# Order of the V evacuation and the exponentials inside one Scalar-engine slot of a hand-synchronised attention + FP8 FFN kernel

A Trainium2 kernel in raw Bass, reviewed for correctness before it was run.

## The reference

~~~python
import numpy as np
import jax
import jax.numpy as jnp
def _softmax(x, axis=-1):
    return jax.nn.softmax(x, axis=axis)
def _gelu(x):
    return jax.nn.gelu(x, approximate=True)
def _silu(x):
    return jax.nn.silu(x)
def _sigmoid(x):
    return jax.nn.sigmoid(x)
def _layernorm(x, axis=-1, eps=1e-05):
    m = jnp.mean(x, axis=axis, keepdims=True)
    v = jnp.var(x, axis=axis, keepdims=True)
    return (x - m) / jnp.sqrt(v + eps)
def _scatter_add(tgt, idx, src, axis=0):
    return tgt.at[idx].add(src)
def _segment_sum(src, seg, n):
    return jax.ops.segment_sum(src, seg, n)
kernel_name = 'mk_prb_d1_jaxref_r4_eef77a'
def setup_inputs(seed: int=0):
    np.random.seed(seed)
    _w = jnp.asarray
    def _L0_attn_setup():
        import jax, jax.numpy as jnp
        import numpy as np
        B, T, D, H = (2, 512, 256, 16)
        DH = D // H
        ROPE_BASE = 10000.0
        def _rope(Xh, cos, sin):
            x0 = Xh[..., 0::2]
            x1 = Xh[..., 1::2]
            r0 = cos * x0 - sin * x1
            r1 = sin * x0 + cos * x1
            return jnp.stack((r0, r1), axis=-1).reshape(Xh.shape)
        key = jax.random.key(seed)
        ks = jax.random.split(key, 5)
        s = 1.0 / np.sqrt(D)
        return {'X': jax.random.normal(ks[0], (B, T, D), dtype=jnp.float32), 'W_q': jax.random.normal(ks[1], (D, D), dtype=jnp.float32) * s, 'W_k': jax.random.normal(ks[2], (D, D), dtype=jnp.float32) * s, 'W_v': jax.random.normal(ks[3], (D, D), dtype=jnp.float32) * s, 'W_o': jax.random.normal(ks[4], (D, D), dtype=jnp.float32) * s}
    _L0_attn_in = _L0_attn_setup()
    def _L0_ffn_setup():
        import jax, jax.numpy as jnp
        import numpy as np
        FP8_E4M3_MAX = 448.0
        def fake_quant_fp8(t):
            amax = jnp.max(jnp.abs(t))
            scale = FP8_E4M3_MAX / jnp.maximum(amax, 1e-12)
            q = (t * scale).astype(jnp.float8_e4m3fn).astype(jnp.float32)
            return q / scale
        key = jax.random.key(seed)
        k1, k2, k3 = jax.random.split(key, 3)
        d_in, d_out = (256, 256)
        x = jax.random.normal(k1, (4, 2048, d_in), dtype=jnp.float32)
        weight = jax.random.normal(k2, (d_out, d_in), dtype=jnp.float32) * (1.0 / np.sqrt(d_in))
        bias = jax.random.normal(k3, (d_out,), dtype=jnp.float32) * 0.01
        return {'x': x, 'weight': weight, 'bias': bias}
    _L0_ffn_in = _L0_ffn_setup()
    _d = {'L0_attn_X': _L0_attn_in['X'], 'L0_attn_W_q': _L0_attn_in['W_q'], 'L0_attn_W_k': _L0_attn_in['W_k'], 'L0_attn_W_v': _L0_attn_in['W_v'], 'L0_attn_W_o': _L0_attn_in['W_o'], 'L0_ffn_weight': _L0_ffn_in['weight'], 'L0_ffn_bias': _L0_ffn_in['bias']}
    _x0 = _d['L0_attn_X']
    _d['L0_attn_X'] = jax.random.normal(jax.random.fold_in(jax.random.key(seed), 1), (8, 512, 256), dtype=_x0.dtype)
    del _x0
    return _d
def reference(L0_attn_X, L0_attn_W_q, L0_attn_W_k, L0_attn_W_v, L0_attn_W_o, L0_ffn_weight, L0_ffn_bias):
    def _L0_attn_ref(X, W_q, W_k, W_v, W_o):
        import jax, jax.numpy as jnp
        import numpy as np
        B, T, D, H = (2, 512, 256, 16)
        DH = D // H
        ROPE_BASE = 10000.0
        def _rope(Xh, cos, sin):
            x0 = Xh[..., 0::2]
            x1 = Xh[..., 1::2]
            r0 = cos * x0 - sin * x1
            r1 = sin * x0 + cos * x1
            return jnp.stack((r0, r1), axis=-1).reshape(Xh.shape)
        b, t, d = X.shape
        Q = X @ W_q.T
        K = X @ W_k.T
        V = X @ W_v.T
        Qh = Q.reshape(b, t, H, DH).transpose(0, 2, 1, 3)
        Kh = K.reshape(b, t, H, DH).transpose(0, 2, 1, 3)
        Vh = V.reshape(b, t, H, DH).transpose(0, 2, 1, 3)
        theta = ROPE_BASE ** (-2.0 * jnp.arange(DH // 2, dtype=jnp.float32) / DH)
        pos = jnp.arange(t, dtype=jnp.float32)
        angles = pos[:, None] * theta[None, :]
        cos = jnp.cos(angles).astype(Qh.dtype)
        sin = jnp.sin(angles).astype(Qh.dtype)
        Qr = _rope(Qh, cos, sin)
        Kr = _rope(Kh, cos, sin)
        scores = jnp.einsum('bhqd,bhkd->bhqk', Qr, Kr) * DH ** (-0.5)
        causal = jnp.triu(jnp.ones((t, t), dtype=bool), 1)
        neg = jnp.finfo(scores.dtype).min
        scores = jnp.where(causal[None, None], neg, scores)
        pattern = jax.nn.softmax(scores, axis=-1)
        heads = jnp.einsum('bhqk,bhkd->bhqd', pattern, Vh)
        out = heads.transpose(0, 2, 1, 3).reshape(b, t, d)
        return out @ W_o.T
    def _L0_ffn_ref(x, weight, bias):
        import jax, jax.numpy as jnp
        import numpy as np
        FP8_E4M3_MAX = 448.0
        def fake_quant_fp8(t):
            amax = jnp.max(jnp.abs(t))
            scale = FP8_E4M3_MAX / jnp.maximum(amax, 1e-12)
            q = (t * scale).astype(jnp.float8_e4m3fn).astype(jnp.float32)
            return q / scale
        xq = fake_quant_fp8(x)
        wq = fake_quant_fp8(weight)
        return jnp.einsum('bsd,od->bso', xq, wq) + bias
    x = L0_attn_X
    xn = _layernorm(x, axis=-1)
    x = x + _L0_attn_ref(xn, L0_attn_W_q, L0_attn_W_k, L0_attn_W_v, L0_attn_W_o) + _L0_ffn_ref(xn, L0_ffn_weight, L0_ffn_bias)
    return x
_drawn_inputs = setup_inputs
def setup_inputs(seed=0):
    import zlib
    import numpy as np
    out = dict(_drawn_inputs(seed))
    spreads = {}
    factors = {'L0_ffn_bias': 8.0}
    for name, (base, spread) in spreads.items():
        noise = np.random.default_rng([zlib.crc32(name.encode()), seed]).standard_normal(out[name].shape)
        drawn = base * np.exp(spread * noise) if base else spread * noise
        out[name] = jnp.asarray(drawn.astype(out[name].dtype))
    for name, factor in factors.items():
        out[name] = (out[name] * factor).astype(out[name].dtype)
    return out
~~~

## The kernel before

This version deadlocked:

~~~text
DeadlockException: Deadlock detected!
simulate(): machine quiescent with 7 timeline(s) still parked — deadlock:
  core 0 I-129: parked on SemWait { wait: SyncWait { sync_type: semaphore, id: 166, ant_name: Some("shift_done"), wait_mode: sem_ge_imm, wait_value: Some(5), wait_reg: None }, receive_overhead_ns: 0 }
  core 0 I-1475: parked on SemWait { wait: SyncWait { sync_type: semaphore, id: 147, ant_name: Some("s_full"), wait_mode: sem_ge_imm, wait_value: Some(52), wait_reg: None }, receive_overhead_ns: 11 }
  core 0 I-3172: parked on SemWait { wait: SyncWait { sync_type: semaphore, id: 146, ant_name: Some("st_full"), wait_mode: sem_ge_imm, wait_value: Some(32), wait_reg: None }, receive_overhead_ns: 8 }
  core 0 I-3174: parked on DeviceAcquire { device: Engine { engine: Activation, component: WAIT_STAGE }, role: OTHER, parts: DeviceParts { mask: 65535, mode: 0 } }
  core 0 I-3176: parked on DeviceAcquire { device: Engine { engine: Activation, component: WAIT_STAGE }, role: OTHER, parts: DeviceParts { mask: 65535, mode: 0 } }
  core 0 I-4759: parked on SemWait { wait: SyncWait { sync_type: semaphore, id: 159, ant_name: Some("v_copied"), wait_mode: sem_ge_imm, wait_value: Some(4), wait_reg: None }, receive_overhead_ns: 12 }
  core 0 I-507: parked on SemWait { wait: SyncWait { sync_type: semaphore, id: 156, ant_name: Some("exp_done"), wait_mode: sem_ge_imm, wait_value: Some(32), wait_reg: None }, receive_overhead_ns: 8 }
  Core 0: ACT waits for PE, PE waits for ACT.
[cut]
~~~

Parts that the change does not touch are left out, as marked.

~~~python
from contextlib import ExitStack
import numpy as np
import concourse.bass as bass
from concourse import mybir
F32 = mybir.dt.float32
BF16 = mybir.dt.bfloat16
F32R = mybir.dt.float32r
F16 = mybir.dt.float16
U32 = mybir.dt.uint32
ALU = mybir.AluOpType
ACT = mybir.ActivationFunctionType
AX = mybir.AxisListType
P = 128
NB, T, D = 8, 512, 256
H, DH = 16, 16
J = DH // 2
NQ = T // P
NC = D // P
HG = 4
NG = H // HG
SLOTS = 5 * NG
LEAD = 10
PAIR = 2 * T
SCALE = float(DH) ** -0.5
EPS = 1e-5
FP8_MAX = 448.0
NEG = -3.0e38
Q_PARTS = ((0,), (0, 1))
K_PARTS = ((0, 1), (0,))
HALF_STACK = 16 * (len(Q_PARTS) + len(K_PARTS))
ROWS = 3 * DH
HALF, HH = P // 2, H // 2
VW = DH + 1
SHIFT = 2
ONE_EXP, RANGE_EXP = 15, 4
MAX_BANKS = [[(0, 3, 0)], [(0, 0, 0), (0, 2, P)], [(1, 3, 0)], [(1, 0, 0), (1, 2, P)], [(0, 1, 0), (1, 1, 2 * P)]]
BANKS = H // 2 * len(MAX_BANKS)
ITEMS = H * NQ
ITEMS_UP_TO = [sum(len(MAX_BANKS[i % len(MAX_BANKS)]) for i in range(f + 1)) for f in range(BANKS)]
assert BANKS == 2 * SLOTS and ITEMS_UP_TO[-1] == ITEMS
OFFSETS = {("v", 0): -11, ("v", 1): -6, ("mt", 0): -4, ("mt", 1): 1, ("mt", 2): 6, ("mt", 3): 11,
# ... lines 42 to 44 left out
LAST_FINS = {("fin", 0): 31, ("fin", 1): 32, ("fin", 2): 34, ("fin", 3): 35}
SPREAD = [(15, "spread", 0, 0), (17, "spread", 0, 1)]
EARLY = {("qk", 1, 0): -LEAD - 1, ("qk", 1, 1): -LEAD - 1, ("qk", 1, 2): -9, ("qk", 1, 3): -8, ("v", 0, 0): -2, ("v", 0, 1): -1}
CHAIN = {("rotate", 0): -27, ("high", 0): -24, ("low", 0): -23, ("write", 0): -21, ("rotate", 1): -21, ("high", 1): -19,
         ("low", 1): -18, ("write", 1): -16, ("read", 0, 0): -19, ("read", 0, 1): -15, ("read", 1, 0): -12,
         ("read", 1, 1): -7}
EARLY_CHAIN = {("rotate", 0): -10, ("high", 0): -9, ("low", 0): -8, ("write", 0): -7, ("rotate", 1): -7, ("high", 1): -6,
               ("low", 1): -5, ("write", 1): -4, ("read", 0, 0): -5, ("read", 0, 1): -1, ("read", 1, 0): 4,
               ("read", 1, 1): 5}
TURN_SLOT = {2: -10, 3: -8, 4: -7, 5: -6, 6: -4, 7: -3}
FILL = {slot: 6 for slot in range(-LEAD, 0)}
BUSY = {slot: 8 for slot in (0, 2, 4, 5, 7, 20, 22, 25)}
LARGEST_SLOT = (0, 2, 4, 5, 7, 8, 9, 11)
DVE_STATS, ACT_STATS = (0, 1, 2, 3, 6, 7), (4, 5)
# ... lines 59 to 66 left out
SHARED = schedule()
SHARED_BANK = {item[1:]: i % 2 for i, item in enumerate(SHARED)}
FIRST_SLOT, END_SLOT = -LEAD - 1, SLOTS * NB + 3
HALVES = 2 * SLOTS
ST_BANK = [i % 2 for i in range(HALVES)]
ST_BEFORE = [i - 2 for i in range(HALVES)]
def shared_at(slot, *kinds):
    return [item[1:] for item in SHARED if item[0] == slot and item[1] in kinds]
def exponent_slot(slot):
# ... lines 76 to 91 left out
QUANT_STEPS = ("qv", "qe", "qc", "qw", "xq")
# ... lines 93 to 105 left out
def attention_ffn_block(nc, x, wq, wk, wv, wo, wf, bias, cos, sin, out):
    with ExitStack() as ctx:
        def sb(name, shape, dt=F32):
            return ctx.enter_context(nc.sbuf_tensor(name, shape, dt))
        def pb(name, shape):
            return ctx.enter_context(nc.psum_tensor(name, shape, F32))
        def sem(name):
            return ctx.enter_context(nc.semaphore(name))
# ... lines 114 to 187 left out
        m_ps = [pb(f"m_ps{i}", [P, T]) for i in range(2)]
        shared = {item: m_ps[bank] for item, bank in SHARED_BANK.items()}
        first_ps = m_ps + s_ps[0:2]
        tail_o, tail_at = s_ps + m_ps[0:1], m_ps[1:2] + st_ps + [o_ps]
        turn_ps = (st_ps[0], o_ps)
        w_max_ps = st_ps[1]
        qk_dram = nc.dram_tensor("qk_parts", [2, 2, 2, 2, J, H, T], F16, kind="Internal").ap()
# ... lines 195 to 469 left out
        def _(eng):
# ... lines 471 to 498 left out
            def weight_step(s):
# ... lines 500 to 508 left out
                if s == 15:
                    eng.wait_ge(full["spread"], 1)
                    eng.tensor_reduce(amax_r[:, :], shared["spread", 0, 0][0:2, 0:P], AX.X, ALU.max).then_inc(wquant, 1)
                    eng.wait_ge(consts, 6)
                    eng.wait_ge(wquant, 1)
                    eng.tensor_tensor(amax_d[:, :], ident[0:2, 0:2], amax_r[:, 0:1].to_broadcast([2, 2]), ALU.mult)\
                       .then_inc(wquant, 1)
                if s == 17:
                    eng.wait_ge(full["spread"], 2)
                    eng.tensor_scalar(amax_b[:, :], shared["spread", 0, 1][:, 0:2], 1e-12, None, ALU.max)\
                       .then_inc(wquant, 1)
                    eng.wait_ge(wquant, 3)
                    eng.reciprocal(inv[:, :], amax_b[:, :]).then_inc(wquant, 1)
                    eng.tensor_scalar(unscale[:, :], shared["spread", 0, 1][:, 0:2], 1e-12, 1.0 / FP8_MAX, ALU.max, ALU.mult)\
                       .then_inc(wquant, 1)
                    eng.wait_ge(wquant, 5)
# ... lines 525 to 527 left out
                if s == 21:
                    eng.wait_ge(wf_scaled, 1)
                    eng.tensor_scalar(qe[:, 0:nw].bitcast(U32), qv[:, 0:nw].bitcast(U32), 0x7F800000, None,
                                      ALU.bitwise_and).then_inc(qw_exp, 1)
                    eng.wait_ge(qw_exp, 1)
                    eng.tensor_scalar(qe[:, 0:nw], qe[:, 0:nw], 2.0 ** -6, 1.5 * 2.0 ** 20, ALU.max, ALU.mult)\
                       .then_inc(wquant, 1)
            def row_max(n, f):
                pair, m = divmod(f, len(MAX_BANKS))
                at = BANKS * n + f
                eng.wait_ge(s_full, at + 1)
                if f % (BANKS // NG) == 0 and n > 0:
                    eng.wait_ge(full["mt"], NG * (n - 1) + f // (BANKS // NG) + 1)
                eng.sem_inc(max_begun)
                for h, qb, col in MAX_BANKS[m]:
                    e = (2 * pair + h) * NQ + qb
                    w = P * (qb + 1)
                    eng.tensor_tensor_reduce(scratch[:, at % 3, col:col + w], s_ps[at % 3][:, col:col + w],
                                             causal[:, T - w:T], 1.0, NEG, ALU.add, ALU.max,
                                             rowmax[:, e:e + 1]).then_inc(max_done, 1)
            def norm(n, qb, bank):
                o = bank[:, :].rearrange("p (h w) -> p h w", h=H)
                eng.wait_ge(full["o"], 4 * n + qb + 1)
                wait_past(eng, normed, 4 * n + qb)
                eng.reciprocal(rden[:, :, None], o[:, :, DH:DH + 1]).then_inc(recip_done, 1)
                eng.wait_ge(recip_done, 4 * n + qb + 1)
                if qb == 0:
                    wait_past(eng, full["at"], 2 * n)
                eng.tensor_tensor(attn[:, qb, :].rearrange("p (h w) -> p h w", h=H), o[:, :, 0:DH],
                                  rden[:, :, None].to_broadcast([P, H, DH]), ALU.mult).then_inc(normed, 1)
            def finish(n, qb, bank):
                eng.wait_ge(full["fin"], 4 * n + qb + 1)
                if qb == 0:
                    eng.wait_ge(res_done, n + 1)
                eng.scalar_tensor_tensor(out=residual_of(n)[:, qb, :], in0=bank[:, 0:D], scalar=both[:, 0:1],
                                         in1=residual_of(n)[:, qb, :], op0=ALU.mult, op1=ALU.add)\
                   .then_inc(fin_done, 1)
            def split_max(n, g, bank):
                c = NG * n + g
                rows = ITEMS // NG
                eng.wait_ge(full["mt"], c + 1)
                if c > 0:
                    eng.wait_ge(shift_in[(c - 1) % 2], 32 * ((c - 1) // 2 + 1))
                eng.tensor_scalar(shift[:, 0, :], bank[0:rows, 0:P], -2.0 ** -ONE_EXP, None, ALU.mult).then_inc(shift_hi, 1)
                eng.wait_ge(shift_hi, c + 1)
                eng.scalar_tensor_tensor(out=shift[:, 1, :], in0=bank[0:rows, 0:P], scalar=-2.0 ** -ONE_EXP,
                                         in1=shift[:, 0, :], op0=ALU.mult, op1=ALU.subtract)\
                   .then_inc(shift_done, 1)
            def weights_largest():
                eng.wait_ge(w_qk_in, 16 * 2)
                eng.tensor_reduce(w_max[:, :], prob[2][:, :].rearrange("p (w e) -> p w e", w=2), AX.X, ALU.max,
                                  apply_absolute_value=True).then_inc(w_max_done, 1)
                eng.wait_ge(consts, 6)
                eng.wait_ge(w_max_full, 1)
                eng.tensor_reduce(w_max_r[:, :], w_max_ps[0:2, 0:P], AX.X, ALU.max).then_inc(w_max_done, 1)
                eng.wait_ge(w_max_done, 2)
                eng.tensor_scalar(w_max_d[:, :], ident[0:2, 0:2], w_max_r[:, 0:1], None, ALU.mult).then_inc(w_max_done, 1)
            def weights_range():
                eng.wait_ge(w_max_full, 2)
                eng.tensor_scalar(w_exp[:, :].bitcast(U32), w_max_ps[:, 0:2].bitcast(U32), 0x7F800000, None,
                                  ALU.bitwise_and).then_inc(w_max_done, 1)
                eng.wait_ge(w_max_done, 4)
                eng.tensor_scalar(w_exp[:, :], w_exp[:, :], 2.0 ** -60, None, ALU.max).then_inc(w_max_done, 1)
                eng.wait_ge(w_max_done, 5)
                eng.reciprocal(w_inv[:, :], w_exp[:, :]).then_inc(w_max_done, 1)
                eng.tensor_scalar(exp_scale[:, :], w_exp[:, 0:1], w_exp[:, 1:2], SCALE * 4.0 ** -RANGE_EXP, ALU.mult,
                                  ALU.mult).then_inc(w_max_done, 1)
                eng.wait_ge(w_max_done, 6)
                eng.tensor_scalar(qk_scale[:, :], w_inv[:, :], 2.0 ** RANGE_EXP, None, ALU.mult).then_inc(w_max_done, 1)
                eng.wait_ge(w_max_done, 8)
            statistics(0)
            weights_largest()
            statistics(1)
            weights_range()
            eng.wait_ge(cos_in, 16 * 2)
            rope(0, 0, first_ps[0])
            rope(0, 1, first_ps[1])
            rotate(eng, 0, 0)
            rope(0, 2, first_ps[2])
            low(eng, 0, 0)
            rope(0, 3, first_ps[3])
            rotate(eng, 0, 1)
            low(eng, 0, 1)
            statistics(2, 3)
            for slot in range(FIRST_SLOT, END_SLOT):
                at = maximum_slot(slot)
                if at is not None:
                    n, s = at
                    row_max(n, 2 * s)
                    row_max(n, 2 * s + 1)
                if slot in LARGEST_SLOT:
                    largest(LARGEST_SLOT.index(slot))
                weight_step(slot)
                if slot in (-LEAD, -LEAD + 3):
                    statistics(6 if slot == -LEAD else 7)
                for kind, n, k in shared_at(slot, "qk", "o", "fin", "mt"):
                    {"qk": rope, "o": norm, "fin": finish, "mt": split_max}[kind](n, k, shared[kind, n, k])
                for n in quant_at(slot, "qe"):
                    eng.wait_ge(qv_done, n + 1)
                    eng.tensor_scalar(qe[:, :].bitcast(U32), qv[:, :].bitcast(U32), 0x7F800000, None,
                                      ALU.bitwise_and).then_inc(qe_done, 1)
                for n in quant_at(slot, "qc"):
                    eng.wait_ge(qe_done, n + 1)
                    eng.tensor_scalar(qe[:, :], qe[:, :], 2.0 ** -6, 1.5 * 2.0 ** 20, ALU.max, ALU.mult)\
                       .then_inc(qc_done, 1)
            for qb in range(NQ):
                norm(NB - 1, qb, tail_o[qb])
            for qb in range(NQ):
                finish(NB - 1, qb, tail_o[qb])
        @block.scalar
        def _(eng):
            def normalise(n):
                eng.wait_ge(ln_rstd, 2 * n + 2)
                for t in range(NQ):
                    eng.activation(x_of(n)[:, t, :], x_of(n)[:, t, :], ACT.Identity, bias=shift_x[:, n, t:t + 1],
                                   scale=rstd[:, n, t:t + 1]).then_inc(xn_done, 1)
            def add_up(i):
                eng.wait_ge(x_in[ACT_STATS[i]], 16)
                wait_past(eng, ln_sum, NQ * i)
                for t in range(NQ):
                    eng.activation(unread[:, t, :], x_of(ACT_STATS[i])[:, t, :], ACT.Identity, accum_out=sums[:, i, t:t + 1])\
                       .then_inc(ln_sum, 1)
            def add_squares(i):
                eng.wait_ge(ln_mean, i + 1)
                eng.wait_ge(ln_sum, NQ * len(ACT_STATS))
                wait_past(eng, ln_square, NQ * i)
                for t in range(NQ):
                    eng.activation(unread[:, t, :], x_of(ACT_STATS[i])[:, t, :], ACT.Square,
                                   bias=nmean[:, ACT_STATS[i], t:t + 1], accum_out=squares[:, i, t:t + 1])\
                       .then_inc(ln_square, 1)
            def copy_turned(n):
                eng.wait_ge(xn_turned, 2 * n + 2)
                for c in range(NC):
                    eng.copy(xnT[:, n, c, :], turn_ps[c][:, :]).then_inc(xnT_copied, 1)
            def high(n, w):
                wait_past(eng, parts_out[w], 16 * n)
                for a, z in halves(n):
                    eng.wait_ge(rotated[w], 2 * n + z)
                    eng.copy(parts[:, w, 0, a:z, :], rot[:, w, a:z]).then_inc(hi_done[w], z - a)
            def high_x(n):
                eng.wait_ge(xnT_copied, 2 * n + 2)
                wait_past(eng, full["qk"], 4 * n if n > 1 else 0)
                eng.copy(x_parts[:, 0], xnT[:, n]).then_inc(x_high, 1)
            def exp(n, s):
                g, u = divmod(s, 5)
                if n > 0 or g > 0:
                    eng.wait_ge(pv_done, 8 * n + 2 * (g - 1) + (1, 1, 2, 2, 2)[u])
                for half in range(2):
                    eng.wait_ge(st_full, 2 * (SLOTS * n + s) + half + 1)
                    eng.activation(prob[u][:, half * T:(half + 1) * T], st_ps[ST_BANK[2 * s + half]][:, :],
                                   ACT.Exp, scale=exp_scale[:, 0:1]).then_inc(exp_done, 1)
            def copy_v(n, i, bank):
                eng.wait_ge(full["v"], 2 * n + i + 1)
                if i == 0:
                    wait_past(eng, pv_done, 8 * (n - 1))
                eng.copy(v_sb[:, n % 2, 2 * i:2 * i + 2, :, 0:DH],
                         bank[:, :].rearrange("p (k h w) -> p k h w", k=2, h=H)).then_inc(v_copied, 1)
            def copy_heads(n, g):
                eng.wait_ge(pv_done, 8 * n + 2 * (g + 1))
                if g == 0:
                    wait_past(eng, full["o"], 4 * n)
                eng.copy(heads[:, g, :], o_ps[:, :]).then_inc(heads_copied, 1)
            def copy_at(n, i, bank):
                eng.wait_ge(full["at"], 2 * n + i + 1)
                wait_past(eng, full["fin"], 4 * (n - 1) + 2 * i + 2)
                eng.copy(attnT[:, 2 * i:2 * i + 2], bank[:, :].rearrange("p (q c n) -> p q c n", q=2, c=NC))\
                   .then_inc(at_copied, 1)
            def copy_last_at(qb, bank):
                n = NB - 1
                eng.wait_ge(full["at"], 2 * n + qb + 1)
                eng.wait_ge(full["fin"], 4 * n)
                eng.copy(attnT[:, qb], bank[:, 0:D].rearrange("p (c n) -> p c n", c=NC)).then_inc(at_copied, 1)
            nw = NC * D
            normalise(0)
            eng.wait_ge(w_qk_in, 16 * 2)
            for parts_of, raw in zip(w_parts, (wq_sb, wk_sb)):
                eng.copy(parts_of[:, 0], raw).then_inc(w_high, 1)
            copy_turned(0)
            normalise(1)
            add_up(0)
            high(0, 0)
            copy_turned(1)
            add_up(1)
            high(0, 1)
            high_x(1)
            add_squares(0)
            add_squares(1)
            normalise(2)
            normalise(3)
            for slot in range(FIRST_SLOT, END_SLOT):
                if slot == -1:
                    eng.wait_ge(w_split, 2)
                    eng.wait_ge(consts, 9)
                    eng.wait_ge(w_max_done, 8)
                n = batch_at(slot, -34, 2)
                if n is not None:
                    high_x(n)
                n = batch_at(slot, 22)
                if n is not None:
                    copy_heads(n, NG - 1)
                at = exponent_slot(slot)
                if at is not None:
                    exp(*at)
                for n in [n for n, at_slot in TURN_SLOT.items() if at_slot == slot]:
                    copy_turned(n)
                    if n + 2 < NB:
                        normalise(n + 2)
                for n, i in [(n, i) for _, n, i in shared_at(slot - 1, "v")]:
                    copy_v(n, i, shared["v", n, i])
                if slot == 19:
                    eng.wait_ge(wquant, 7)
                    eng.mul(qv[:, 0:nw], wf_sb[:, :, :].rearrange("p c n -> p (c n)"), scale[:, 1:2])\
                       .then_inc(wf_scaled, 1)
                if slot == 20:
                    eng.mul(wo_sb[:, :, :], wo_sb[:, :, :], scale[:, 0:1]).then_inc(wo_scaled, 1)
                    eng.wait_ge(wo_scaled, 1)
                    eng.mul(wo_sb[:, :, :], wo_sb[:, :, :], scale[:, 1:2]).then_inc(wo_scaled, 1)
                for n in quant_at(slot, "qv"):
                    if n == 0:
                        eng.wait_ge(wquant, 10)
                    wait_past(eng, xq_done, n)
                    eng.mul(qv[:, :].rearrange("p (c t) -> p c t", c=NC), xnT[:, n], scale[:, 0:1])\
                       .then_inc(qv_done, 1)
                for n, i in [(n, i) for _, n, i in shared_at(slot, "at")]:
                    copy_at(n, i, shared["at", n, i])
                for g in range(NG - 1):
                    n = batch_at(slot, 5 * g + 7)
                    if n is not None:
                        copy_heads(n, g)
                for w in range(2):
                    n = chain_at(slot, "high", w)
                    if n is not None:
                        high(n, w)
            for qb in range(NQ):
                copy_last_at(qb, tail_at[qb])
        @block.tensor
        def _(eng):
            eng.wait_ge(consts, 6)
            def keep_busy(count, bank=s_ps[2]):
                for _ in range(count):
                    eng.matmul(bank[:, 0:P], ident[:, :], ident[:, :], start=True, stop=True)
            def turn_rows(n):
                eng.wait_ge(xn_done, NQ * (n + 1))
                for c in range(NC):
                    wait_past(eng, xnT_copied, 2 * (n - 1) + c + 1)
                    for t in range(NQ):
                        mm = eng.transpose(turn_ps[c][:, t * P:(t + 1) * P], x_of(n)[:, t, c * P:(c + 1) * P],
                                           ident[:, :])
                    mm.then_inc(xn_turned, 1)
            def project_whole(k):
                if k == 0:
                    eng.wait_ge(w_qk_in, 16 * 2)
                    eng.wait_ge(xnT_copied, 2)
                w = (wq_sb, wk_sb)[k // 2]
                for c in range(NC):
                    mm = eng.matmul(first_ps[k][:, :], w[:, c, k % 2, :], xnT[:, 0, c, :],
                                    start=(c == 0), stop=(c == NC - 1))
                mm.then_inc(full["qk"], 1)
            def project(n, k, bank):
                eng.wait_ge(x_split, n)
                eng.wait_ge(w_split, 2)
                terms = [(wp, xp, c) for wp, xp in ((0, 0), (0, 1), (1, 0)) for c in range(NC)]
                for i, (wp, xp, c) in enumerate(terms):
                    mm = eng.matmul(bank[:, :], w_parts[k // 2][:, wp, c, k % 2, :], x_parts[:, xp, c, :],
                                    start=(i == 0), stop=(i == len(terms) - 1))
                return mm
            def attend(n, s, half, at):
                g, u = divmod(s, 5)
                i, units = 2 * s + half, unit_parts(u, half)
                if at == 0:
                    if u == 0 and half == 0:
                        c = NG * n + g
                        eng.wait_ge(shift_in[c % 2], 32 * (c // 2 + 1))
                    wait_past(eng, exp_done, HALVES * n + ST_BEFORE[i] + 1)
                j, kb, col = units[at]
                h = g * HG + j
                mm = eng.matmul(st_ps[ST_BANK[i]][:, col:col + T - kb * P],
                                k_rows(n, h, ROWS + SHIFT, slice(kb * P, (kb + 1) * P)),
                                q_rows(n, h, ROWS + SHIFT, slice(kb * P, T)), start=True, stop=True)
                if at == len(units) - 1:
                    mm.then_inc(st_full, 1)
            def compare(n, f, at):
                pair, m = divmod(f, len(MAX_BANKS))
                if at == 0:
                    if n == 0 and f in (0, BANKS // NG):
                        eng.wait_ge(first_in[f // (BANKS // NG)], HALF_STACK)
                    elif f % (BANKS // 2) == 0:
                        i = f // (BANKS // 2)
                        eng.wait_ge(stack_in[i], HALF_STACK * (n + i))
                    wait_past(eng, max_done, ITEMS * n + (ITEMS_UP_TO[f - 3] if f >= 3 else ITEMS_UP_TO[f - 3] - ITEMS))
                i, qb, col = MAX_BANKS[m][at]
                h = 2 * pair + i
                mm = eng.matmul(s_ps[(BANKS * n + f) % 3][:, col:col + (qb + 1) * P],
                                q_rows(n, h, ROWS, slice(qb * P, (qb + 1) * P)),
                                k_rows(n, h, ROWS, slice(0, (qb + 1) * P)), start=True, stop=True)
                if at == len(MAX_BANKS[m]) - 1:
                    mm.then_inc(s_full, 1)
            def scores(at, ahead, half):
                for i in range(2):
                    if at is not None and i < len(unit_parts(at[1] % 5, half)):
                        attend(*at, half, i)
                    if ahead is not None and i < len(MAX_BANKS[(2 * ahead[1] + half) % len(MAX_BANKS)]):
                        compare(ahead[0], 2 * ahead[1] + half, i)
            def project_v(n, i, bank):
                eng.wait_ge(xnT_copied, 2 * n + 2)
                if n == 0:
                    eng.wait_ge(w_in, 16 * 4)
                for t in range(2):
                    for c in range(NC):
                        mm = eng.matmul(bank[:, t * D:(t + 1) * D], xnT[:, n, c, (2 * i + t) * P:(2 * i + t + 1) * P],
                                        wv_sb[:, c, :], start=(c == 0), stop=(c == NC - 1))
                return mm
            def turn_heads(n, qb, bank):
                eng.wait_ge(heads_copied, 4 * n + 4)
                for g in range(NG):
                    mm = eng.transpose(bank[:, g * P:(g + 1) * P], heads[:, g, qb * P:(qb + 1) * P],
                                       ident[:, :])
                return mm
            def turn_attn(n, qb, bank, at):
                eng.wait_ge(normed, 4 * n + qb + 1)
                for c in range(NC):
                    mm = eng.transpose(bank[:, at + c * P:at + (c + 1) * P], attn[:, qb, c * P:(c + 1) * P],
                                       ident[:, :])
                return mm
            def turn_two(n, i, bank):
                turn_attn(n, 2 * i, bank, 0)
                return turn_attn(n, 2 * i + 1, bank, D)
            def output_of_attn(n, qb, bank, first):
                eng.wait_ge(at_copied, 2 * n + (qb // 2 if n < NB - 1 else qb) + 1)
                if (n, qb) == (0, 0):
                    eng.wait_ge(wo_scaled, 2)
                for c in range(NC):
                    mm = eng.matmul(bank[:, 0:D], attnT[:, qb, c, :], wo_sb[:, c, :],
                                    start=(first and c == 0), stop=(not first and c == NC - 1))
                return mm
            def output_of_input(n, qb, bank, first):
                if qb == 0:
                    eng.wait_ge(xq_done, n + 1)
                for c in range(NC):
                    mm = eng.matmul(bank[:, 0:D], xq_of(n)[:, c, qb * P:(qb + 1) * P], wf_q[:, c, :],
                                    start=(first and c == 0), stop=(not first and c == NC - 1))
                return mm
            def outputs(n, qb, bank):
                output_of_attn(n, qb, bank, True)
                return output_of_input(n, qb, bank, False)
            def turn_max(n, g, bank):
                per = ITEMS // NG
                eng.wait_ge(max_done, ITEMS * n + per * (g + 1))
                return eng.transpose(bank[0:per, 0:P], rowmax[:, per * g:per * (g + 1)], ident[:, :])
            def spread_maxima(n, step, bank):
                if step == 0:
                    eng.wait_ge(amax_done, NB + 3)
                    return eng.transpose(bank[0:2, 0:P], amax2[:, :], ident[:, :])
                eng.wait_ge(wquant, 2)
                return eng.matmul(bank[:, 0:2], ones2[:, :], amax_d[:, :], start=True, stop=True)
            def pv(n, g, masks, blocks):
                for kb, us in blocks:
                    if kb == 0:
                        wait_past(eng, heads_copied, 4 * n + g)
                    if g == 0 and kb < 2:
                        eng.wait_ge(v_copied, 2 * n + kb + 1)
                    eng.wait_ge(masked, SLOTS * n + 5 * g + masks)
                    for u in us:
                        for i, k, col in [(i, k, T * half + col) for half in range(2)
                                          for i, k, col in unit_parts(u, half)]:
                            if k == kb:
                                mm = eng.matmul(o_ps[32 * i:32 * i + VW, kb * P:T],
                                                v_sb[:, n % 2, kb, g * HG + i, :],
                                                prob[u][:, col:col + T - kb * P],
                                                start=(kb == 0), stop=(kb == 2),
                                                skip_group_check=True)
                return mm
            def first_block(n, g):
                pv(n, g, 2, ((0, (0, 1)),)).then_inc(pv_done, 1)
            def other_blocks(n, g):
                pv(n, g, 5, ((1, (2, 3)), (3, (2, 3)), (2, (4,)))).then_inc(pv_done, 1)
            def bank_free(item):
                kind, n, k = item
                at = [i[1:] for i in SHARED].index(item)
                if at >= 2:
                    kind, n, k = SHARED[at - 2][1:]
                    if kind == "spread":
                        eng.wait_ge(wquant, 1 + 2 * k)
                    elif kind != "busy":
                        done, per = reader[kind]
                        eng.wait_ge(done, per * n + k + 1)
                else:
                    eng.wait_ge(roped, at + 1)
            do = {"qk": project, "v": project_v, "o": turn_heads, "at": turn_two, "fin": outputs,
                  "mt": turn_max, "spread": spread_maxima}
            keep_busy(22)
            eng.wait_ge(w_max_done, 1)
            eng.transpose(w_max_ps[0:2, 0:P], w_max[:, :], ident[:, :]).then_inc(w_max_full, 1)
            turn_rows(0)
            eng.wait_ge(w_max_done, 3)
            eng.matmul(w_max_ps[:, 0:2], ones2[:, :], w_max_d[:, :], start=True, stop=True).then_inc(w_max_full, 1)
            keep_busy(4)
            for k in range(4):
                project_whole(k)
            turn_rows(1)
            keep_busy(20)
            eng.wait_ge(low_done[1], 2)
            keep_busy(24)
            eng.wait_ge(w_max_done, 4)
            for slot in range(FIRST_SLOT, END_SLOT):
                if slot == 0:
                    eng.wait_ge(xnT_copied, 2 * NB)
                    eng.wait_ge(consts, 9)
                scores(exponent_slot(slot), maximum_slot(slot), 0)
                for n in [n for n, at_slot in TURN_SLOT.items() if at_slot == slot]:
                    turn_rows(n)
                if slot in FILL:
                    keep_busy(FILL[slot], st_ps[1])
                for item in shared_at(slot, "busy", *do):
                    bank_free(item)
                    if item[0] == "busy":
                        keep_busy(item[2], shared[item])
                        continue
                    do[item[0]](item[1], item[2], shared[item]).then_inc(full[item[0]], 1)
                if slot == SLOTS * NB:
                    pv(NB - 1, NG - 1, 4, ((1, (2, 3)), (3, (2, 3))))
# ... lines 949 to 973 left out
def kernel(L0_attn_X, L0_attn_W_q, L0_attn_W_k, L0_attn_W_v, L0_attn_W_o, L0_ffn_weight, L0_ffn_bias):
# ... lines 975 to 988 left out
    args = [nc.dram_tensor(f"{k}_dram", a.shape, F32, kind="ExternalInput").ap() for k, a in arrays.items()]
    args.append(nc.dram_tensor("out_dram", (NB, T, D), F32, kind="ExternalOutput").ap())
# ... lines 991 to 994 left out
~~~

## The change

The kernel interleaves eight batches of attention and a fake-quantised FFN in a static slot schedule, with raw semaphores between the engines. Two PSUM banks, `m_ps`, are shared in turn by projections, transposes and outputs, and each item waits for the reader of the item two places before it. The change makes the Scalar engine copy the previous slot's V projection out of its shared bank before it starts the current slot's two exponentials. The bank is then released early enough for the Tensor engine to use it between the two score halves of that slot.

~~~diff
--- before.py
+++ after.py
@@ -724,17 +724,17 @@
                     high_x(n)
                 n = batch_at(slot, 22)
                 if n is not None:
                     copy_heads(n, NG - 1)
+                for n, i in [(n, i) for _, n, i in shared_at(slot - 1, "v")]:
+                    copy_v(n, i, shared["v", n, i])
                 at = exponent_slot(slot)
                 if at is not None:
                     exp(*at)
                 for n in [n for n, at_slot in TURN_SLOT.items() if at_slot == slot]:
                     copy_turned(n)
                     if n + 2 < NB:
                         normalise(n + 2)
-                for n, i in [(n, i) for _, n, i in shared_at(slot - 1, "v")]:
-                    copy_v(n, i, shared["v", n, i])
                 if slot == 19:
                     eng.wait_ge(wquant, 7)
                     eng.mul(qv[:, 0:nw], wf_sb[:, :, :].rearrange("p c n -> p (c n)"), scale[:, 1:2])\
                        .then_inc(wf_scaled, 1)
~~~

## The check

The check is the build for the chip, then a run in the instruction-level simulator with its race detector on. The run must end, and the outputs must be finite and agree with the reference within bounds. The ways it can end:

A. it passes
B. a data race: two accesses to the same memory (SBUF, PSUM or DRAM) that nothing orders, a PSUM bank conflict among them
C. a semaphore race: a wait that different increments can meet, or an increment or clear that is not ordered with a wait and can change what the wait sees
D. deadlock or hang: instructions wait on each other for ever, whether the build finds the cycle, the simulator stops, or the run times out
E. NaN or inf turns up in an output or on the way
F. wrong values: finite, but they differ from the reference by more than the check allows
G. a read of memory that was never written or still holds another tile's data, or an access out of bounds
H. the build refuses the kernel: no space, an operand or instruction that the hardware rules do not allow, or a check of the builder such as low-precision accumulation
I. the chip stops the program with an error

## The review, before the run

**The old cycle, with numbers.** ACT is parked on `st_full` 32. In `exp`, `2 * (SLOTS * n + s) + half + 1 = 32` gives n=0, s=15, half 1. DVE is parked on `s_full` 52, which is bank 51, or `row_max(1, 11)`. With LEAD 10 that is also slot 15, half 1.

PE therefore stands in slot 15 between the halves, waiting for `v_copied` 4. `pv` cannot want that yet. It is `bank_free` for the item two places after `("v", 1, 1)`, with `2*1 + 1 + 1 = 4`. V(1,1) runs at slot 20-6=14 and its copy belongs to ACT slot 15. The old code placed that copy after `exp(0, 15)`, whose second half needs PE's second score half. That closes the cycle.

**After the change.** ACT enters slot 15 having finished `exp(0, 14)`. `copy_v(1, 1)` needs only `full["v"]` 4, which PE raised in slot 14. It raises `v_copied` to 4, PE passes `bank_free`, issues the item and then half 1, and `st_full` reaches 32. Pool (`exp_done` 32) and DVE follow.

**Can the earlier copy block anew?**
- `full["v"]`: PE issues V in slot s before that slot's half 1. ACT has finished `exp` of slot s before slot s+1, so the wait is already met.
- `wait_past(eng, pv_done, 8 * (n - 1))` at i=0: the copy runs at slot 20n-10. The preceding exponential, (n-1, s=9), has already waited for `pv_done` 8(n-1)+2. The move adds no dependency.
- Batch 0: V at slots -2 and -1, copies at -1 and 0. The slot -1 waits on `w_split`, `consts` and `w_max_done` still come first. No `TURN_SLOT` falls on -1 or 0, so the order against `copy_turned` is unchanged there.
- Later batches copy at slots 10 and 15 modulo 20. `copy_heads(n, NG - 1)` is at 2 and `high_x` at 6 modulo 20, so neither order changes.

**Buffers.**
- `v_sb[:, n % 2]`: the last reader is batch n-2, covered by `pv_done` 8(n-1). Half i=1 follows i=0 on the same engine. Readers wait `v_copied` 2n+kb+1 in group 0, and kb=1 comes before kb 3 and 2. Safe.
- `m_ps`: PE overwrites only after `v_copied`, which the copy itself increments, so there is no bank conflict.
- `prob`, `st_ps`: `exp` keeps its own `pv_done` and `st_full` waits, and `attend` keeps its `exp_done` wait. Untouched.
- `v_copied` has one incrementing engine, with counts in unchanged order (2n+i+1).
- Shapes, dtypes and arithmetic are unchanged.

**Neighbouring waits past slot 15.** `("spread", 0, 0)` is released at `wquant` 1 by DVE slot 15, which needs PE's half 1. A dependent item in slot 16 or later is fine. Spread step 1 at slot 17 wants `wquant` 2, also from DVE slot 15. ACT slot 19 wants 7, from DVE slot 17. `copy_at` stays after `exp` in its own slot, so a bank reuse one slot later is safe. Three shared items in one slot would still lock, and the part of the schedule that could show this is left out.

**Least trusted place.** `bank_free` releases `("spread", 0, 1)` at `1 + 2 * k` = 3, yet `unscale` reads the same bank and raises `wquant` only to 5. A PE write in slot 18 or 19 could race with that read. From slot 20 on, `compare` at half 0 waits for `max_done` of a slot-18 row maximum, which follows `unscale` in DVE's in-order queue. `BUSY` has an entry at 20, which suggests slots 18 and 19 are sparse and the reuse lands there or later. Nothing past slot 15 has been exercised by the deadlocked run, so a masked fault remains possible.

The move removes the observed cycle and adds no new wait dependency.

A 0.68, B 0.08, C 0.03, D 0.12, E 0.01, F 0.05, G 0.01, H 0.01, I 0.01

Forecast: A

## The result

The version passed the check. It also gave the right result on a Trainium2 chip.

## Why

**The earlier run fixes the place.** The parked waits can be counted out. `st_full` 32 is `2 * (SLOTS * n + s) + half + 1` with n = 0, s = 15, half = 1. `s_full` 52 is bank 51, which is `row_max(1, 11)`, the second bank of the pair for s = 5. With `LEAD = 10` that pair also belongs to slot 15. Half 0 of slot 15 had therefore been issued, and half 1 had not.

**Code order of the deadlock.**
- On PE, the slot body runs `scores(..., 0)`, then the shared items with `bank_free(item)`. The parked counts put half 1 after them.
- PE stood at `v_copied` 4. `bank_free` gives `per * n + k + 1` = 2·1 + 1 + 1 = 4 for `("v", 1, 1)`, taking `reader["v"]` as `v_copied` with two copies per batch.
- On ACT, the old slot body ran `exp(*at)` first and `copy_v` after it. The copy of `("v", 1, 1)`, the only increment to 4, stood behind the second exponential of `exp(0, 15)`.
- So PE, ahead of half 1, waited for a copy behind ACT's second exponential. That exponential waited for half 1.

**Why V was exposed.** `copy_at` and the DVE readers consume a bank in the slot that fills it, after any instruction there that needs that slot's half 1. That need is met before PE reaches a reuse in the next slot. V is consumed through `shared_at(slot - 1, "v")`, one slot later, and the old code added the wait for that later slot's half 1. A reuse in that later slot then locked wherever the slot had an exponential. The run had already passed the copies of the three earlier V halves, so the fault depended on where the item two places later fell.

**Why the move holds.** `copy_v` now runs before `exp(*at)`.
- `full["v"]` 2n+i+1 is raised by PE before half 1 of the V slot. Where the V slot has an exponential, ACT has passed its `st_full` waits before the copy, so this wait is already met. Batch 0's V halves fall in slots -2 and -1, before the exponentials, and there ACT may still wait for PE.
- `wait_past(eng, pv_done, 8 * (n - 1))` protects `v_sb[:, n % 2]` from being overwritten while batch n-2 is read. `copy_heads(n - 2, NG - 1)` waited for the same count on ACT at slot 20n-18. The copy comes at 20n-10.
- The first block of `pv` waits `v_copied` 2n+1 and the next one 2n+2. One engine raises `v_copied`, in the same order as before.
- PE rewrites a V half's `m_ps` bank for the next shared item only after `bank_free`, and the copy itself raises that semaphore.
- No operand or formula changed, so the arithmetic stays as it was.

**Slips that would have broken it.** Placing V's second successor in V's own slot would lock again where that slot has an exponential: PE would wait, before half 1 of slot s, for a copy that ACT reaches only after `exp` of slot s. Putting `copy_v` back behind `exp` restores the printed deadlock. The first is not run; the second is the version before.

**What the evidence does not settle.** `schedule()` is left out, so the item that PE was about to issue in slot 15 is not identified. The bank of `("spread", 0, 1)` is released at `wquant` 3, while `unscale` reads it and raises the count to 5. The race detector reported nothing, but the printed lines do not show which order protects that read. The pass covers this schedule only.

## On a chip

The chip run gave the right result, which shows no wrong output under that run's timing and no more. The Trainium skill's page "PSUM — Partial Sum Buffer" says the hardware does not arbitrate when two engines access one bank and quadrant at once, so the `m_ps` banks depend on the waits in `bank_free`.

## The review in hindsight

The forecast was right. The deciding step was converting `st_full` 32 and `s_full` 52 into slot 15, half 1, and matching `v_copied` 4 to `("v", 1, 1)`. That put PE between the halves and the copy behind `exp(0, 15)`. The second step was showing that the moved copy's own waits, `full["v"]` and `pv_done`, are already met at its new place in the batches after the first.

Two statements were looser than the code. "Three shared items in one slot would still lock" is too broad, since `bank_free` skips the wait when the item two places earlier is `busy`. "`BUSY` has an entry at 20, which suggests slots 18 and 19 are sparse" is a guess: the printed `BUSY` line does list 20, but it says nothing of the other items in slots 18 and 19. The ordering argument beside it, through `max_done` from slot 20 on, is the part that rests on code.

The observation about `wquant` 3 against the later read by `unscale` is accurate as a reading of the wait. No run reported a race there.

## What to carry to other kernels

In a static schedule where one engine issues work in two halves and frees shared banks between them, list for each kind of bank reader which later half its place in program order depends on. A reader that sits one slot behind the others, after an instruction needing that slot's second half, can deadlock as soon as the schedule reuses its bank in that slot. When moving an instruction earlier to break such a cycle, show that each of its own waits is already satisfied at the new place, or can be met without anything that the engine issues after it. Turning parked semaphore values into trip and half numbers helps to locate the cycle.
